# A change to a kernel

A Trainium2 kernel in Tile for eight cores. Each change is traced through the code before it is run; then its result is given, and at the end why.

## The kernel

This version passes the check below. Parts that the changes do not touch are left out, as marked.

~~~python
import concourse.bass as bass
import concourse.tile as tile
from concourse import mybir
from concourse.libnrt import CoreAddress, get_dma_mask_from_physical, logical_to_physical_core_id
F32 = mybir.dt.float32
BF = mybir.dt.bfloat16
F16 = mybir.dt.float16
I32 = mybir.dt.int32
A = mybir.AluOpType
ACT = mybir.ActivationFunctionType
AX = mybir.AxisListType
ENG = mybir.EngineType
SH = ("core_a", "core_b", "hbm")
E_, C_ = 14, 32
NH = E_ * C_
NX = 4
def input_shard_spec():
    return {"x": (SH, None, None), "ctx_1024": (SH, None, None)}
def kernel(tc, ins, outs):
    nc = tc.nc
    with (
        tc.sbuf_pool(name="const", bufs=1) as cp,
        tc.sbuf_pool(name="work", bufs=2) as wp,
        tc.psum_pool(name="sm", bufs=4) as ps,
    ):
        mine = cp.tile([128, 4, 256], BF, name="mine")
        with tc.manual_schedule():
            compute(tc, ins, mine, cp, wp, ps)
        gather_out(tc, outs[0], mine, cp)
def gather_out(tc, out, mine, cp):
    nc = tc.nc
    every = cp.tile([128, 4, 8, 256], BF, name="every")
# ... lines 33 to 49 left out
def load_ids(nc, xidi, engine):
    return nc.values_load_multi_w_load_instructions(xidi[0:1, 0:NX], engines=[engine], min_val=0, max_val=E_ - 1, skip_runtime_bounds_check_because="a count of experts clamped to 13")[1]
def compute(tc, ins, mine, cp, wp, ps):
    nc = tc.nc
    V, S, T, G = nc.vector, nc.scalar, nc.tensor, nc.gpsimd
    xs = cp.tile([128, 4, 256], BF, name="xs")
    cs = cp.tile([128, 4, 256], BF, name="cs")
    wn = {nm: cp.tile([128, 2, 256], BF, name="wn_" + nm) for nm in ("wq", "wk", "wv", "dense")}
    def wload(eng, nm):
        eng.dma_start(out=wn[nm][:], in_=ins[f"L0_xattn_{nm}_w"][:, :].rearrange("(c p) i -> p c i", p=128))
    def bload(eng, dst, nm, b):
        eng.dma_start(out=dst[:, b : b + 2, :], in_=ins[nm][b : b + 2, :, :].rearrange("b p d -> p b d"))
    bcb = cp.tile([128, 2, 2], BF, name="bcb")
    rw = cp.tile([128, 2, E_], BF, name="rw")
    gg = cp.tile([128, 2], BF, name="gg")
    bdc = cp.tile([128, 2], BF, name="bdc")
    bdr = cp.tile([128, 256], BF, name="bdr")
    b1s = cp.tile([128, 512], BF, name="b1s")
    b2s = cp.tile([128, 256], BF, name="b2s")
    w1s = cp.tile([128, E_, 2, 512], BF, name="w1s")
    w2s = cp.tile([128, E_, 4, 256], BF, name="w2s")
    def load1(e):
        nc.sync.dma_start(out=w1s[:, e : e + 2], in_=ins["L0_ffn_w1"][e : e + 2].rearrange("e (k p) f -> p e k f", p=128))
    def load2(e):
        nc.sync.dma_start(out=w2s[:, e : e + 2], in_=ins["L0_ffn_w2"][e : e + 2].rearrange("e (k p) d -> p e k d", p=128))
# ... lines 75 to 101 left out
    xn = cp.tile([128, 4, 256], BF, name="xn")
    xnT = [cp.tile([128, 2, 256], BF, name="xnT%d" % h) for h in range(2)]
    xT = [cp.tile([128, 2, 256], BF, name="xT%d" % h) for h in range(2)]
    cT = [cp.tile([128, 2, 256], BF, name="cT%d" % h) for h in range(2)]
    mv = cp.tile([128, 4, 2], F32, name="mv")
    sts = cp.tile([128, 4, 6], F32, name="sts")
    rs1 = cp.tile([128, 4], F32, name="rs1")
    tg = cp.tile([128, 2], F32, name="tg")
    wT = {nm: cp.tile([128, 2, 256], BF, name="wT_" + nm) for nm in ("wk", "wv")}
    pm = cp.tile([128, 1], F32, name="pm")
    rwc = cp.tile([128, 2, E_], F32, name="rwc")
    rhl = cp.tile([128, 2, 2, E_], BF, name="rhl")
    KT = [cp.tile([128, 2, 256], BF, name="KT%d" % h) for h in range(2)]
    wqm = [cp.tile([128, 2, 2, 4, 2, 16], BF, name="wqm%d" % hh) for hh in range(2)]
    Qm = [[cp.tile([128, 2, 256], BF, name="Qm%d%d" % (h, hh)) for hh in range(2)] for h in range(2)]
    et = [cp.tile([128, 2, 16], F32, name="et%d" % h) for h in range(2)]
    Ve = [cp.tile([128, 2, 16, 17], BF, name="Ve%d" % h) for h in range(2)]
    x1 = cp.tile([128, 4, 256 + E_], F32, name="x1")
    OT = [cp.tile([128, 2, 128], BF, name="OT%d" % b) for b in range(4)]
    OH = cp.tile([128, 4, E_], BF, name="OH")
    lm = cp.tile([128, 4, E_], F32, name="lm")
    mx = cp.tile([128, 4], F32, name="mx")
    slot = cp.tile([128, 4], F32, name="slot")
    hN = cp.tile([128, 4, 256], BF, name="hN")
    mv2 = cp.tile([128, 4, 2], F32, name="mv2")
    st2 = cp.tile([128, 4, 6], F32, name="st2")
    rs2 = cp.tile([128, 4], F32, name="rs2")
    wt_ = cp.tile([128, 4], F32, name="wt_")
    nmr = cp.tile([128, 4], F32, name="nmr")
    P = cp.tile([128, 4, NH + 128], BF, name="P")
    wdr = cp.tile([128, 2, 256 + E_], BF, name="wdr")
    e0t = cp.tile([128, 1], BF, name="e0t")
    bdt = cp.tile([128, 2], BF, name="bdt")
    pes, rps, ops, dps, ons, otps, kps, qps, vps = {}, {}, {}, {}, {}, {}, {}, {}, {}
    ones = cp.tile([128, 512], BF, name="ones")
    V.memset(ones[:, 0:128], 1.0)
    V.memset(ones[:, 128:512], 1.0)
    eps = cp.tile([128, 1], F32, name="eps")
    V.memset(eps[:], 1e-5)
    nmean = cp.tile([128, 128], BF, name="nmean")
# ... lines 142 to 148 left out
    ident = cp.tile([128, 128], BF, name="ident")
    G.affine_select(out=ident[:], in_=ones[:, 0:128], pattern=[[1, 128]], compare_op=A.is_equal, fill=0.0, base=0, channel_multiplier=-1)
# ... lines 151 to 153 left out
    warm = pb.tile([128, 512], F32, name="warm", tag="big")
    for i in range(5):
        T.matmul(warm[:], lhsT=ones[:, 0:128], rhs=ones[:], start=True, stop=True)
    pi = cp.tile([128, 1], I32, name="pi")
    pim = cp.tile([128, 2], I32, name="pim")
    G.iota(pi[:], pattern=[[0, 1]], base=0, channel_multiplier=1)
    hsel = cp.tile([128, 8], BF, name="hsel")
    G.affine_select(out=hsel[:], in_=ones[:, 0:8], pattern=[[-16, 8]], compare_op=A.is_ge, fill=0.0, base=0, channel_multiplier=1)
    G.affine_select(out=hsel[:], in_=hsel[:], pattern=[[16, 8]], compare_op=A.is_ge, fill=0.0, base=15, channel_multiplier=-1)
    bqh = cp.tile([128, 2, 16], BF, name="bqh")
    G.memset(bqh[:], 0.0)
    ustr = cp.tile([128, 128], BF, name="ustr")
    G.affine_select(out=ustr[:], in_=ones[:, 0:128], pattern=[[1, 128]], compare_op=A.is_gt, fill=0.0, base=0, channel_multiplier=-1)
    tri = cp.tile([128, 128], BF, name="tri")
    G.affine_select(out=tri[:], in_=ones[:, 0:128], pattern=[[1, 128]], compare_op=A.is_ge, fill=0.0, base=0, channel_multiplier=-1)
    crow = cp.tile([128, 256 + E_], BF, name="crow")
    G.memset(crow[:], 0.0)
    e0 = cp.tile([128, 1], BF, name="e0")
    G.memset(e0[:], 0.0)
    G.memset(e0[0:1, :], 1.0)
    base = cp.tile([128, E_], BF, name="base")
    G.memset(base[:], 0.0)
    G.iota(base[0:1, :], pattern=[[256, E_]], base=-6144, channel_multiplier=0, allow_small_or_imprecise_dtypes=True)
    big = cp.tile([128, 128], BF, name="big")
    G.tensor_scalar(out=big[:], in0=ident[:], scalar1=4096.0, scalar2=None, op0=A.mult)
    iot = cp.tile([128, E_, C_], F16, name="iot")
    G.iota(iot[:], pattern=[[256, E_], [1, C_]], base=-2048, channel_multiplier=0, allow_small_or_imprecise_dtypes=True)
    EI = cp.tile([128, E_, C_], BF, name="EI")
    iop = cp.tile([128, 3], F32, name="iop")
    kv = cp.tile([128, NX, E_], F32, name="kv")
    ev = cp.tile([128, NX, E_], F32, name="ev")
    rv = cp.tile([128, NX, C_], F32, name="rv")
    k32 = cp.tile([128, NX], F32, name="k32")
    RB = cp.tile([128, 2, 2, 128], F16, name="RB")
    ovc = cp.tile([128, 4], F32, name="ovc")
    ovb = cp.tile([128, 2], BF, name="ovb")
    identh = cp.tile([128, 128], F16, name="identh")
    thr = cp.tile([128, 15], F32, name="thr")
    U2 = cp.tile([128, 3, E_], BF, name="U2")
    E3 = cp.tile([128, 2, 128], BF, name="E3")
    w1x = cp.tile([128, NX, 2, 512], BF, name="w1x")
    w2x = cp.tile([128, NX, 4, 256], BF, name="w2x")
    def moe_consts():
        G.memset(EI[:], 1.0)
        for q in range(4):
            G.affine_select(out=EI[32 * q : 32 * q + 32], in_=EI[32 * q : 32 * q + 32], pattern=[[1, E_], [0, C_]], compare_op=A.is_equal, fill=0.0, base=0, channel_multiplier=-1)
        G.tensor_copy(identh[:], ident[:])
        G.tensor_copy(E3[:, :, 0:64], EI[:, 12:14, :].rearrange("p e c -> p (e c)").unsqueeze(1).to_broadcast([128, 2, 64]))
    moe_consts()
    for c in range(2):
        G.tensor_tensor(out=bqh[:, c, 8 * c : 8 * c + 8], in0=hsel[:], in1=bcb[:, 0, c : c + 1].to_broadcast([128, 8]), op=A.mult)
    G.iota(thr[:], pattern=[[C_, 15]], base=0, channel_multiplier=0, allow_small_or_imprecise_dtypes=True)
    for i, op in enumerate((A.is_gt, A.is_ge, A.is_equal)):
        G.affine_select(out=U2[:, i], in_=ones[:, 0:E_], pattern=[[1, E_]], compare_op=op, fill=0.0, base=0, channel_multiplier=-1)
# ... lines 208 to 215 left out
    def transp(src, b):
        pt = ps.tile([128, 2, 256], BF, name="pt_in", tag="sm")
        for j in range(2):
            for c in range(2):
                T.transpose(pt[:, c, j * 128 : j * 128 + 128], src[:, b + j, c * 128 : c * 128 + 128], ident[:])
        return pt
    def wtransp(w):
        pt = ps.tile([128, 2, 256], BF, name="pt_w", tag="sm")
        for ic in range(2):
            for oc in range(2):
                T.transpose(pt[:, ic, oc * 128 : oc * 128 + 128], w[:, oc, ic * 128 : ic * 128 + 128], ident[:])
        return pt
    def stats(b):
        V.bn_stats(sts[:, b, :], xs[:, b, :])
    def aggr(b):
        V.bn_aggr(mv[:, b, :], sts[:, b, :])
    def norm1(b):
        V.tensor_scalar(out=xn[:, b, :], in0=xs[:, b, :], scalar1=mv[:, b, 0:1], scalar2=rs1[:, b : b + 1], op0=A.subtract, op1=A.mult)
    def rstd1(b):
        S.activation(rs1[:, b : b + 2], mv[:, b : b + 2, 1], ACT.Ln, bias=eps[:])
        S.activation(rs1[:, b : b + 2], rs1[:, b : b + 2], ACT.Exp, scale=-0.5)
    def project(nm, src, h, dst):
        dst[h] = ps.tile([128, 2, 256], F32, name=nm, tag="sm")
        for c in range(2):
            for ic in range(2):
                T.matmul(dst[h][:, c, :], lhsT=wT[nm][:, ic, c * 128 : c * 128 + 128], rhs=src[h][:, ic, :], start=c == 0 and ic == 0, stop=c == 1 and ic == 1)
    def queries(h):
        qps[h] = [ps.tile([128, 2, 256], F32, name="qp", tag="sm") for _ in range(2)]
        for hh in range(2):
            for c in range(2):
                for ic in range(2):
                    T.matmul(qps[h][hh][:, c, :], lhsT=wqm[hh][:, ic, c].rearrange("p g a d -> p (g a d)"), rhs=xnT[h][:, ic, :], start=c == 0 and ic == 0, stop=c == 1 and ic == 1)
    def values(h):
        vps[h] = ps.tile([128, 2, 256], F32, name="vp", tag="sm")
        for j in range(2):
            b = 2 * h + j
            for ic in range(2):
                T.matmul(vps[h][:, j, :], lhsT=cT[h][:, ic, j * 128 : j * 128 + 128], rhs=wT["wv"][:, ic, :], start=j == 0 and ic == 0, stop=j == 1 and ic == 1)
    tps = {}
    def key_factor(h):
        tps[h] = ps.tile([128, 2, 16], F32, name="tp", tag="sm")
        for j in range(2):
            b = 2 * h + j
            for c in range(2):
                T.matmul(tps[h][:, j, :], lhsT=KT[h][:, c, j * 128 : j * 128 + 128], rhs=bqh[:, c, :], start=j == 0 and c == 0, stop=j == 1 and c == 1)
    def key_exp(h):
        S.activation(et[h][:], tps[h][:], ACT.Exp, scale=0.25)
    def vext(h):
        V.tensor_tensor(out=Ve[h][:, :, :, 0:16], in0=vps[h][:].rearrange("p j (h d) -> p j h d", h=16), in1=et[h][:].unsqueeze(3).to_broadcast([128, 2, 16, 16]), op=A.mult)
        V.tensor_copy(Ve[h][:, :, :, 16], et[h][:])
    def scores(i):
        b, half = divmod(i, 2)
        sp = pb.tile([128, 2, 4, 128], F32, name="sp", tag="big")
# ... lines 269 to 279 left out
        pe = wp.tile([128, 8, 128], BF, name="pe", bufs=6)
# ... lines 281 to 284 left out
    def mask(i):
        V.tensor_tensor(out=pes[i][:], in0=pes[i][:], in1=tri[:].unsqueeze(1).to_broadcast([128, 8, 128]), op=A.mult)
    def pv(i):
        b, half = divmod(i, 2)
        if half == 0:
            ops[b] = ps.tile([128, 16, 17], F32, name="op_", tag="sm")
        pe = pes[i]
        for j in range(2):
            for c in range(2):
                for hh in range(2):
                    h = c * 8 + (2 * half + j) * 2 + hh
                    T.matmul(ops[b][:, h, :], lhsT=pe[:, j * 4 + c * 2 + hh, :], rhs=Ve[b // 2][:, b % 2, h, :], start=True, stop=True)
    rcs = cp.tile([128, 4, 16], F32, name="rcs")
    def denom(b):
        V.reciprocal(rcs[:, b, :], ops[b][:, :, 16])
    def heads_scale(b):
        On = wp.tile([128, 16, 16], BF, name="On")
        V.tensor_tensor(out=On[:], in0=ops[b][:, :, 0:16], in1=rcs[:, b, :].unsqueeze(2).to_broadcast([128, 16, 16]), op=A.mult)
        ons[b] = On
    def heads_out(b):
        denom(b)
        heads_scale(b)
    def heads_T(b):
        otp = ps.tile([128, 2, 128], BF, name="otp", tag="sm")
        Onf = ons[b][:].rearrange("p h d -> p (h d)")
        for c in range(2):
            T.transpose(otp[:, c, :], Onf[:, c * 128 : c * 128 + 128], ident[:])
        otps[b] = otp
    def heads_evac(b):
        S.copy(OT[b][:], otps[b][:]) if b > 0 else V.tensor_copy(OT[b][:], otps[b][:])
    def dense_pre(b):
        dp = ps.tile([128, 256 + E_], F32, name="dp", tag="sm") if b == 0 else ps2.tile([128, 256 + E_], F32, name="dp", tag="sm2")
        dps[b] = dp
        T.matmul(dp[:], lhsT=ones[:, 0:128], rhs=crow[:], start=True, stop=False)
        T.matmul(dp[:, 0:256], lhsT=ident[:], rhs=xs[:, b, :], start=False, stop=False)
        for c in range(2):
            T.matmul(dp[:, 256:], lhsT=xT[b // 2][:, c, 128 * (b % 2) : 128 * (b % 2) + 128], rhs=rhl[:, 0, c, :], start=False, stop=False)
            T.matmul(dp[:, 256:], lhsT=xT[b // 2][:, c, 128 * (b % 2) : 128 * (b % 2) + 128], rhs=rhl[:, 1, c, :], start=False, stop=False)
    def dense(b):
        dp = dps[b]
        for c in range(2):
            T.matmul(dp[:], lhsT=OT[b][:, c, :], rhs=wdr[:, c, :], start=False, stop=c == 1)
    def top1(b):
        V.reduce_max(mx[:, b : b + 1], dps[b][:, 256:], axis=AX.X)
    def onehot(b):
        V.tensor_scalar(out=OH[:, b, :], in0=dps[b][:, 256:], scalar1=mx[:, b : b + 1], scalar2=None, op0=A.is_equal)
    def stats2(b):
        V.bn_stats(st2[:, b, :], dps[b][:, 0:256])
    def aggr2(b):
        V.bn_aggr(mv2[:, b, :], st2[:, b, :])
    def rstd2(b, n=1):
        S.activation(rs2[:, b : b + n], mv2[:, b : b + n, 1], ACT.Ln, bias=eps[:])
        S.activation(rs2[:, b : b + n], rs2[:, b : b + n], ACT.Exp, scale=-0.5)
    def nmr2(b):
        G.tensor_scalar(out=nmr[:, b : b + 1], in0=mv2[:, b, 0:1], scalar1=rs2[:, b : b + 1], scalar2=-1.0, op0=A.mult, op1=A.mult)
    def norm2(b, eng):
        if eng is S:
            S.activation(hN[:, b, :], x1[:, b, 0:256], ACT.Identity, scale=rs2[:, b : b + 1], bias=nmr[:, b : b + 1])
        else:
            eng.tensor_scalar(out=hN[:, b, :], in0=x1[:, b, 0:256], scalar1=mv2[:, b, 0:1], scalar2=rs2[:, b : b + 1], op0=A.subtract, op1=A.mult)
    def keep(b):
        S.copy(x1[:, b, :], dps[b][:])
    def rank(b):
        rp = ps2.tile([128, E_], F32, name="rp", tag="rp", bufs=1) if b < 3 else ps2.tile([128, E_], F32, name="rp", tag="sm2", bufs=3)
        T.matmul(rp[:], lhsT=ones[:, 0:128], rhs=base[:], start=True, stop=False)
        if b % 2:
            T.matmul(rp[:], lhsT=ones[:, 0:128], rhs=OH[:, b - 1, :], start=False, stop=False)
        T.matmul(rp[:], lhsT=big[:], rhs=OH[:, b, :], start=False, stop=False)
        T.matmul(rp[:], lhsT=ustr[:], rhs=OH[:, b, :], start=False, stop=True)
        rps[b] = rp
    def slots(b):
        V.reduce_max(slot[:, b : b + 1], rps[b][:], axis=AX.X)
    def place(b, eng):
        eng.tensor_scalar(out=P[:, b, 0:NH], in0=iot[:].rearrange("p e c -> p (e c)"), scalar1=slot[:, b : b + 1], scalar2=None, op0=A.is_equal)
    sbc = cp.tile([128, 512], F16, name="sbc")
    Xg = cp.tile([128, 2, 2, 512], BF, name="Xg")
    def gps2():
        return [ps.tile([128, NH], F32, name="gp", tag="sm") for _ in range(2)]
    def warm_up(t, n):
        T.matmul(t[:, 0:n], lhsT=ones[:, 0:128], rhs=ones[:, 0:n], start=True, stop=True)
    def gather(gps, b):
        for c in range(2):
            T.matmul(gps[c][:], lhsT=hN[:, b, c * 128 : c * 128 + 128], rhs=P[:, b, 0:NH], start=b % 2 == 0, stop=b % 2 == 1)
    def spill_counts(cn):
        for h in range(2):
            for b in (2 * h, 2 * h + 1):
                T.matmul(cn[0:E_, h : h + 1], lhsT=OH[:, b, :], rhs=ones[:, 0:1], start=b == 0, stop=b == 3)
    def spill_blocks(cn):
        V.tensor_scalar(out=ovc[0:E_, 0:2], in0=cn[0:E_, 0:2], scalar1=float(C_), scalar2=0.0, op0=A.subtract, op1=A.max)
        V.tensor_tensor(out=ovc[0:E_, 2:3], in0=ovc[0:E_, 0:1], in1=ovc[0:E_, 1:2], op=A.add)
        tj = wp.tile([128, 15], F32, name="tj")
        V.tensor_scalar(out=tj[0:E_, :], in0=thr[0:E_, :], scalar1=ovc[0:E_, 2:3], scalar2=None, op0=A.is_lt, op1=A.add, accum_out=ovc[0:E_, 3:4])
        V.tensor_copy(ovb[0:E_, 1:2], ovc[0:E_, 0:1])
        V.tensor_copy(ovb[0:E_, 0:1], ovc[0:E_, 3:4])
    def spill_prefix(cxp):
        T.matmul(cxp[:, 0, :], lhsT=ovb[:, 0:1].to_broadcast([128, 128]), rhs=U2[:, 1, :], start=True, stop=False)
        T.matmul(cxp[:, 1, :], lhsT=ovb[:, 1:2].to_broadcast([128, 128]), rhs=U2[:, 2, :], start=False, stop=True)
    V.tensor_scalar(out=pim[:, 1:2], in0=pi[:], scalar1=31, scalar2=None, op0=A.bitwise_and)
    V.tensor_copy(pm[:], pim[:, 1:2])
    V.memset(ovb[:], 0.0)
    stats(0)
    stats(1)
    aggr(0)
    aggr(1)
    rstd1(0)
    stats(2)
    stats(3)
    ptk = wtransp(wn["wk"])
    S.copy(wT["wk"][:], ptk[:])
# ... lines 394 to 424 left out
    rsum = ps.tile([128, E_], F32, name="rsum", tag="sm")
    T.matmul(rsum[:], lhsT=nmean[:], rhs=rw[:, 0, :], start=True, stop=False)
    T.matmul(rsum[:], lhsT=nmean[:], rhs=rw[:, 1, :], start=False, stop=True)
    V.tensor_tensor(out=rwc[:], in0=rw[:], in1=rsum[:].unsqueeze(1).to_broadcast([128, 2, E_]), op=A.add)
    V.tensor_scalar(out=tg[:], in0=tg[:], scalar1=1.0, scalar2=None, op0=A.add)
    scores(2)
    S.copy(KT[1][:], kps[1][:])
# ... lines 432 to 436 left out
    vext(0)
    V.scalar_tensor_tensor(out=iop[:], in0=pm[:].to_broadcast([128, 3]), scalar=-7.0, in1=iop[:], op0=A.mult, op1=A.add)
    V.tensor_copy(rhl[:, 0], rwc[:])
    V.reciprocal(tg[:], tg[:])
    V.tensor_tensor(out=rhl[:, 1], in0=rwc[:], in1=rhl[:, 0], op=A.subtract)
    V.tensor_scalar(out=tg[:], in0=tg[:], scalar1=-2.0, scalar2=1.0, op0=A.mult, op1=A.add)
    V.tensor_scalar(out=e0t[:], in0=e0[:], scalar1=tg[:, 0:1], scalar2=None, op0=A.mult)
    V.tensor_scalar(out=bdt[:], in0=bdc[:], scalar1=tg[:, 0:1], scalar2=None, op0=A.mult)
    scores(4)
    key_factor(1)
    key_exp(1)
    ptd = wtransp(wn["dense"])
    V.tensor_scalar(out=wdr[:, :, 0:256], in0=ptd[:], scalar1=tg[:, 0:1], scalar2=None, op0=A.mult)
    values(1)
    pv(0)
    wrp = ps.tile([128, 2, E_], F32, name="wrp", tag="sm")
    for ic in range(2):
        for oc in range(2):
            T.matmul(wrp[:, ic, :], lhsT=wn["dense"][:, oc, ic * 128 : ic * 128 + 128], rhs=rhl[:, 0, oc, :], start=(ic == 0 and oc == 0), stop=(ic == 1 and oc == 1))
    V.tensor_scalar(out=wdr[:, :, 256:], in0=wrp[:], scalar1=tg[:, 0:1], scalar2=None, op0=A.mult)
    vext(1)
    scores(5)
# ... lines 459 to 461 left out
    crp = ps.tile([1, 256 + E_], F32, name="crp", tag="sm")
# ... lines 463 to 475 left out
    scores(7)
    pbc.__exit__(None, None, None)
    ps2c = tc.psum_pool(name="sm2", bufs=3)
    ps2 = ps2c.__enter__()
    pv(3)
    heads_out(1)
# ... lines 482 to 525 left out
    onehot(2)
    V.scalar_tensor_tensor(out=nmr[:, 1:2], in0=mv2[:, 1, 0:1], scalar=-1.0, in1=rs2[:, 1:2], op0=A.mult, op1=A.mult)
    onehot(3)
    norm2(1, S)
# ... lines 530 to 538 left out
    gather(gpa, 0)
    aggr2(2)
    aggr2(3)
    slots(2)
    slots(3)
    rstd2(2, 2)
    place(2, V)
    place(3, V)
    keep(3)
    gather(gpa, 1)
    S.copy(Xg[:, 0, 0, 0:NH], gpa[0][:])
    S.copy(Xg[:, 1, 0, 0:NH], gpa[1][:])
    G.tensor_tensor(out=lm[:], in0=x1[:, :, 256:], in1=mx[:].unsqueeze(2).to_broadcast([128, 4, E_]), op=A.subtract)
    G.tensor_tensor(out=lm[:], in0=lm[:], in1=rs2[:].unsqueeze(2).to_broadcast([128, 4, E_]), op=A.mult)
    okt = cp.tile([128, 256], BF, name="okt")
    for i, (t, lo, hi) in enumerate(((rcs[:].rearrange("p b h -> p (b h)"), 1e-25, 1e13), (et[0][:].rearrange("p b h -> p (b h)"), 1e-17, 1e17), (et[1][:].rearrange("p b h -> p (b h)"), 1e-17, 1e17))):
        n, o = (64, 0) if i == 0 else (32, 128 + 64 * (i - 1))
        G.tensor_scalar(out=okt[:, o : o + n], in0=t, scalar1=lo, scalar2=None, op0=A.is_ge)
        G.tensor_scalar(out=okt[:, o + n : o + 2 * n], in0=t, scalar1=hi, scalar2=None, op0=A.is_le)
    cn = ps2.tile([128, 64], F32, name="cn", tag="rp", bufs=1)
    cxp = cn[:, 8 : 8 + 2 * E_].rearrange("p (i e) -> p i e", i=2)
    spill_counts(cn)
    norm2(2, V)
    norm2(3, V)
    S.activation(lm[:], lm[:], ACT.Exp)
    S.preload_act_table_set("gelu_and_others")
    spill_blocks(cn)
    sloth = cp.tile([128, 4], F16, name="sloth")
    V.tensor_copy(sloth[:], slot[:])
    warm_up(gpb[0], 448)
    gather(gpb, 2)
    gather(gpb, 3)
    spill_prefix(cxp)
    bp = ps2.tile([128, 512], F32, name="bp", tag="sm2", bufs=3)
    for b in range(4):
        T.matmul(bp[:, b * 128 : b * 128 + 128], lhsT=sloth[:, b : b + 1].to_broadcast([128, 128]), rhs=identh[:], start=b == 0, stop=b == 3)
    V.tensor_copy(Xg[:, 0, 1, 0:NH], gpb[0][:])
    V.tensor_copy(Xg[:, 1, 1, 0:NH], gpb[1][:])
    S.copy(sbc[:], bp[:])
    HT = cp.tile([128, 4, 2, 512], BF, name="HT")
    BUFS = {"sm": (ps, 4), "sm2": (ps2, 3), "rp": (ps2, 1)}
    def bank(tag, shape, name):
        pool, n = BUFS[tag]
        return pool.tile(shape, F32, name=name, tag=tag, bufs=n)
    def bias1(lo, hi, tags):
        n = (hi - lo) * C_
        hps = [bank(t, [128, 2, n], "hp") for t in tags]
        for m in range(4):
            T.matmul(hps[m][:], lhsT=b1s[32 * m : 32 * m + 32, m * 128 : m * 128 + 128], rhs=EI[32 * m : 32 * m + 32, lo:hi, :].rearrange("p e c -> p (e c)").unsqueeze(1).to_broadcast([32, 2, n]), start=True, stop=False)
        return hps
    def mlp1(hps, m, lo, hi):
        for e in range(lo, hi):
            for k in range(2):
                T.matmul(hps[m][:, :, (e - lo) * C_ : (e - lo + 1) * C_], lhsT=w1s[:, e, k, m * 128 : m * 128 + 128], rhs=Xg[:, k, :, e * C_ : e * C_ + C_], start=False, stop=(k == 1 and e == hi - 1))
        S.activation(HT[:, m, :, lo * C_ : hi * C_], hps[m][:], ACT.Gelu)
    def mlp1x():
        hp = bank("sm", [128, 4, 2, 64], "hpx")
        for m in range(4):
            T.matmul(hp[:, m], lhsT=b1s[0:32, m * 128 : m * 128 + 128], rhs=E3[0:32, :, 64:128], start=m == 0, stop=False)
        for x in range(NX):
            h, s = divmod(x, 2)
            for m in range(4):
                for k in range(2):
                    T.matmul(
                        hp[:, m, h, s * C_ : s * C_ + C_],
                        lhsT=w1x[:, x, k, m * 128 : m * 128 + 128],
                        rhs=Xg[:, k, h, NH + s * C_ : NH + s * C_ + C_],
                        start=False,
                        stop=(m == 3 and x == NX - 1 and k == 1),
                    )
        S.activation(HT[:, :, :, NH:].rearrange("p m h s -> p (m h) s"), hp[:].rearrange("p m h s -> p (m h) s"), ACT.Gelu)
    order = [(0, 0), (0, 1), (0, 2), (1, 0), (0, 3), (1, 3), (1, 1), (1, 2)]
    tiles_of = {0: (0, 1, 2, 4, 5), 1: (3, 4, 5, 6, 7)}
    PT = cp.tile([128, 8, 512], BF, name="PT")
    iopx = cp.tile([128, 4], F32, name="iopx")
    Ys = cp.tile([128, 8, 256], BF, name="Ys")
    def pt_tile(eng, i):
        h, j = order[i]
        if j < 3:
            sl = slice(256 * h, 256 * h + 256)
            eng.tensor_scalar(out=PT[:, i, sl], in0=sbc[:, sl], scalar1=iop[:, j : j + 1], scalar2=None, op0=A.is_equal)
        else:
            for t in range(2):
                sl = slice(256 * t, 256 * t + 256)
                eng.tensor_scalar(out=PT[:, i, sl], in0=sbc[:, sl], scalar1=iopx[:, 2 * t + h : 2 * t + h + 1], scalar2=None, op0=A.is_equal)
    def mlp2(i):
        yp = yps[i // 2]
        h, j = order[i]
        for m in range(4):
            for a in range(4):
                e = 4 * j + a
                w = w2s[:, e, m, :] if e < E_ else w2x[:, 2 * h + e - E_, m, :]
                T.matmul(yp[a * 32 : a * 32 + 32, i % 2, :], lhsT=HT[:, m, h, e * C_ : e * C_ + C_], rhs=w, start=False, stop=(m == 3 and i % 2 == 1))
    def bias2():
        for r in range(2):
            for q in range(4):
                h, j = order[2 * q + r]
                lhsT = EI[32 * q : 32 * q + 32, 4 * j : 4 * j + 4, :].rearrange("p e c -> p (e c)") if j < 3 else E3[32 * q : 32 * q + 32, h, :]
                T.matmul(yps[q][:, r, :], lhsT=lhsT, rhs=b2s[32 * q : 32 * q + 32, :], start=r == 0, stop=False)
    def unperm(b):
        up = bank("sm", [128, 256], "up")
        ts = tiles_of[b // 2]
        for i in ts:
            T.matmul(up[:], lhsT=PT[:, i, b * 128 : b * 128 + 128], rhs=Ys[:, i, :], start=i == ts[0], stop=i == ts[-1])
        V.scalar_tensor_tensor(out=mine[:, b, :], in0=up[:], scalar=wt_[:, b : b + 1], in1=x1[:, b, 0:256], op0=A.mult, op1=A.add)
    def yevac(eng, q):
        o, i_ = Ys[:, 2 * q : 2 * q + 2, :], yps[q][:]
        if eng is S:
            S.copy(o, i_)
        else:
            V.tensor_copy(o, i_)
    def bc14(x):
        return x.unsqueeze(1).to_broadcast([128, NX, E_])
    le = cp.tile([128, NX, E_], F32, name="le")
    le2 = cp.tile([128, NX, E_], F32, name="le2")
    xid = cp.tile([128, NX], F32, name="xid")
    xidi = cp.tile([1, NX], I32, name="xidi")
    pre = cp.tile([128, NX], F32, name="pre")
    ova = cp.tile([128, NX], F32, name="ova")
    x256 = cp.tile([128, NX], F32, name="x256")
    nxt = cp.tile([1, 1], F32, name="nxt")
    off = cp.tile([128, NX, C_], F32, name="off")
    inv = cp.tile([128, NX, C_], F32, name="inv")
    def bcC(x):
        return x.unsqueeze(2).to_broadcast([128, NX, C_])
    def rcode(h):
        return RB[:, h, :, 64:128].rearrange("p t (s c) -> p t s c", s=2)
    def spill_ids():
        V.tensor_tensor(out=le[:], in0=bc14(cxp[:, 0, :]), in1=kv[:], op=A.is_le)
        V.reduce_sum(xid[:], le[:], axis=AX.X)
        V.tensor_copy(nxt[:], cxp[0:1, 0, E_ - 1 : E_])
        V.tensor_tensor(out=le2[:], in0=le[:], in1=bc14(cxp[:, 0, :]), op=A.mult)
        V.tensor_scalar(out=xidi[:], in0=xid[0:1, :], scalar1=float(E_ - 1), scalar2=None, op0=A.min)
    def spill_codes():
        V.tensor_tensor(out=le[:], in0=ev[:], in1=xid[:].unsqueeze(2).to_broadcast([128, NX, E_]), op=A.is_equal)
        V.reduce_max(pre[:], le2[:], axis=AX.X)
        V.tensor_tensor(out=le[:], in0=le[:], in1=bc14(cxp[:, 1, :]), op=A.mult)
        V.scalar_tensor_tensor(out=pre[:], in0=pre[:], scalar=-float(C_), in1=k32[:], op0=A.mult, op1=A.add)
        V.reduce_sum(ova[:], le[:], axis=AX.X)
        V.tensor_scalar(out=x256[:], in0=xid[:], scalar1=256.0, scalar2=float(C_ - 2048), op0=A.mult, op1=A.add)
        V.tensor_tensor(out=ova[:], in0=pre[:], in1=ova[:], op=A.subtract)
        V.tensor_tensor(out=pre[:], in0=pre[:], in1=x256[:], op=A.add)
        V.tensor_tensor(out=off[:], in0=rv[:], in1=bcC(ova[:]), op=A.add)
        V.tensor_tensor(out=x256[:], in0=x256[:], in1=ova[:], op=A.add)
        V.tensor_tensor(out=rcode(0), in0=ts(rv[:]), in1=ts(bcC(pre[:])), op=A.add)
        V.tensor_scalar(out=inv[:], in0=off[:], scalar1=0.0, scalar2=8192.0, op0=A.is_lt, op1=A.mult)
        V.tensor_tensor(out=off[:], in0=rv[:], in1=bcC(x256[:]), op=A.add)
        spill_place(0)
        V.tensor_tensor(out=rcode(1), in0=ts(off[:]), in1=ts(inv[:]), op=A.add)
        spill_place(1)
        spill_place(2)
        spill_place(3)
    def ts(x):
        return x.rearrange("p (t s) c -> p t s c", t=2)
    def spill_place(b):
        V.tensor_scalar(out=P[:, b, NH:].rearrange("p (t s) -> p t s", t=2), in0=RB[:, b // 2, :, 64:128], scalar1=slot[:, b : b + 1], scalar2=None, op0=A.is_equal)
    def spill_gather():
        xp = bank("sm", [128, 2, 128], "xp")
        for c in range(2):
            for b in range(4):
                T.matmul(xp[:, c, :], lhsT=hN[:, b, c * 128 : c * 128 + 128], rhs=P[:, b, NH:], start=(c == 0 and b == 0), stop=(c == 1 and b == 3))
        return xp
    def spill_w(eng, dst, src, ids, k):
        eng.tensor_copy(dst[:, k], src[:, bass.ds(ids[k], 1)].rearrange("p a k f -> p (a k) f"))
    def fill(shape, dt, name):
        return cp.tile(shape, dt, name="f_" + name)
    Qf, Kf, Vf = Xg, w1x[:, 1], w1x[:, 2].rearrange("p k (b d) -> p (k b) d", b=2)
    hT, w1f, w2f, Hf = w1x[:, 3], w1x[:, 0], w2x[:, 0], HT[:, :, 0, :]
    x21, x22, x23 = (w2x[:, i].rearrange("p m d -> p (m d)") for i in (1, 2, 3))
    sel, pf = x21[:, 0:512], x21[:, 512:1024].rearrange("p (h k) -> p h k", h=4)
# ... lines 709 to 717 left out
    def plain():
        V.reduce_sum(bqm[:], bqh[:].rearrange("p c (g a) -> p a c g", a=2), axis=AX.X)
        for h in range(2):
            sl = slice(256 * h, 256 * h + 256)
            for hh in range(2):
                V.tensor_tensor(out=Qf[:, hh, :, sl], in0=Qm[h][hh][:], in1=bqm[:, hh, :].unsqueeze(2).to_broadcast([128, 2, 256]), op=A.add)
            V.tensor_copy(Kf[:, :, sl], KT[h][:])
            vp = bank("sm", [128, 2, 256], "fv")
            for j in range(2):
                for ic in range(2):
                    T.matmul(vp[:, j, :], lhsT=cT[h][:, ic, j * 128 : j * 128 + 128], rhs=wT["wv"][:, ic, :], start=j + ic == 0, stop=j + ic == 2)
            V.tensor_copy(Vf[:, 2 * h : 2 * h + 2, :], vp[:])
        G.memset(negm[:], 0.0)
        G.affine_select(out=negm[:], in_=negm[:], pattern=[[-1, 128]], compare_op=A.is_ge, fill=-1e9, base=0, channel_multiplier=1)
        G.iota(rev[:], pattern=[[-1, E_]], base=E_, channel_multiplier=0, allow_small_or_imprecise_dtypes=True)
        with tc.For_i(0, 4) as b:
            plain_batch(b)
        V.memset(ec[:], 0.0)
        with tc.For_i(0, E_) as e:
            plain_expert(e)
        V.memset(wt_[:], 0.0)
        G.memset(HT[:], 0.0)
        G.memset(Ys[:], 0.0)
    def plain_batch(b):
        V.tensor_copy(Kb, Kf[:, :, bass.ds(b * 128, 128)])
# ... lines 743 to 746 left out
        for q in range(4):
            sq = bank("sm", [128, 4, 128], "fs")
            r = slice(32 * q, 32 * q + 32)
            for c in range(2):
                for hh in range(2):
                    T.matmul(sq[:, 2 * c + hh, :], lhsT=Qb[r, hh, c, :], rhs=Kb[r, c, :], start=True, stop=True)
            V.scalar_tensor_tensor(out=sf[:], in0=sq[:], scalar=0.25, in1=negm[:].unsqueeze(1).to_broadcast([128, 4, 128]), op0=A.mult, op1=A.add)
            V.reduce_max(m4[:], sf[:], axis=AX.X)
            V.tensor_tensor(out=sf[:], in0=sf[:], in1=m4[:].unsqueeze(2).to_broadcast([128, 4, 128]), op=A.subtract)
            S.activation(sf[:], sf[:], ACT.Exp)
            V.reduce_sum(s4[:], sf[:], axis=AX.X)
            V.reciprocal(s4[:], s4[:])
            V.tensor_tensor(out=pf, in0=sf[:], in1=s4[:].unsqueeze(2).to_broadcast([128, 4, 128]), op=A.mult)
            tp = ps.tile([128, 4, 128], BF, name="ft", tag="sm")
            for i in range(4):
                T.transpose(tp[:, i, :], pf[:, i, :], ident[:])
            V.tensor_copy(pT, tp[:])
            of = bank("sm", [128, 2, 2, 16], "fo")
            for c in range(2):
                for hh in range(2):
                    h = 8 * c + 2 * q + hh
                    T.matmul(of[:, c, hh, :], lhsT=pT[:, 2 * c + hh, :], rhs=Vb[:, 16 * h : 16 * h + 16], start=True, stop=True)
            V.tensor_copy(Of[:, :, q].rearrange("p c a d -> p c (a d)"), of[:].rearrange("p c a d -> p c (a d)"))
        for src, dst in ((Of[:].rearrange("p c q a d -> p (c q a d)"), OTf), (xb, xTf)):
            tp = ps.tile([128, 2, 128], BF, name="ft", tag="sm")
            for c in range(2):
                T.transpose(tp[:, c, :], src[:, c * 128 : c * 128 + 128], ident[:])
            V.tensor_copy(dst[:], tp[:])
        dp = bank("sm", [128, 256 + E_], "fd")
        T.matmul(dp[:], lhsT=ones[:, 0:128], rhs=crow[:], start=True, stop=False)
        T.matmul(dp[:, 0:256], lhsT=ident[:], rhs=xb, start=False, stop=False)
        for c in range(2):
            for i in range(2):
                T.matmul(dp[:, 256:], lhsT=xTf[:, c, :], rhs=rhl[:, i, c, :], start=False, stop=False)
            T.matmul(dp[:], lhsT=OTf[:, c, :], rhs=wdr[:, c, :], start=False, stop=c == 1)
        V.tensor_copy(x1[:, bass.ds(b, 1), 0:256].rearrange("p a d -> p (a d)"), dp[:, 0:256])
        V.reduce_max(c1[:, 0:1], dp[:, 256:], axis=AX.X)
        V.scalar_tensor_tensor(out=c14[:], in0=dp[:, 256:], scalar=c1[:, 0:1], in1=rev[:], op0=A.is_equal, op1=A.mult)
        V.reduce_max(c1[:, 1:2], c14[:], axis=AX.X)
        V.tensor_scalar(out=idf[:, bass.ds(b, 1)], in0=c1[:, 1:2], scalar1=-1.0, scalar2=float(E_), op0=A.mult, op1=A.add)
        V.bn_stats(bst[:], dp[:, 0:256])
        V.bn_aggr(c1[:, 2:4], bst[:])
        S.activation(c1[:, 4:5], c1[:, 3:4], ACT.Ln, bias=eps[:])
        S.activation(c1[:, 4:5], c1[:, 4:5], ACT.Exp, scale=-0.5)
        V.tensor_scalar(out=hf, in0=dp[:, 0:256], scalar1=c1[:, 2:3], scalar2=c1[:, 4:5], op0=A.subtract, op1=A.mult)
        V.tensor_scalar(out=e14[:], in0=dp[:, 256:], scalar1=c1[:, 0:1], scalar2=c1[:, 4:5], op0=A.subtract, op1=A.mult)
        S.activation(e14[:], e14[:], ACT.Exp)
        V.reduce_sum(c1[:, 5:6], e14[:], axis=AX.X)
        V.reciprocal(c1[:, 5:6], c1[:, 5:6])
        V.tensor_scalar(out=wf[:, bass.ds(b, 1)], in0=c1[:, 5:6], scalar1=tg[:, 1:2], scalar2=None, op0=A.mult)
        tp = ps.tile([128, 2, 128], BF, name="ft", tag="sm")
        for c in range(2):
            T.transpose(tp[:, c, :], hf[:, c * 128 : c * 128 + 128], ident[:])
        V.tensor_copy(hT[:, :, bass.ds(b * 128, 128)], tp[:])
    def plain_expert(e):
        G.tensor_copy(w1f, w1s[:, bass.ds(e, 1)].rearrange("p a k f -> p (a k) f"))
        G.tensor_copy(w2f, w2s[:, bass.ds(e, 1)].rearrange("p a k f -> p (a k) f"))
        V.tensor_scalar(out=sel, in0=pm[:].to_broadcast([128, 512]), scalar1=ec[:], scalar2=None, op0=A.is_equal)
        V.tensor_scalar(out=mk[:], in0=idf[:], scalar1=ec[:], scalar2=None, op0=A.is_equal)
        V.tensor_tensor(out=mk[:], in0=mk[:], in1=wf[:], op=A.mult)
        V.tensor_scalar(out=ec[:], in0=ec[:], scalar1=1.0, scalar2=None, op0=A.add)
        for m in range(4):
            hp = bank("sm", [128, 512], "fh")
            T.matmul(hp[:], lhsT=b1s[0:32, m * 128 : m * 128 + 128], rhs=sel[0:32, :], start=True, stop=False)
            for k in range(2):
                T.matmul(hp[:], lhsT=w1f[:, k, m * 128 : m * 128 + 128], rhs=hT[:, k, :], start=False, stop=k == 1)
            S.activation(Hf[:, m, :], hp[:], ACT.Gelu)
        for b in range(4):
            yp = bank("sm", [128, 256], "fy")
            T.matmul(yp[:], lhsT=sel[0:32, 0:128], rhs=b2s[0:32, :], start=True, stop=False)
            for m in range(4):
                T.matmul(yp[:], lhsT=Hf[:, m, b * 128 : b * 128 + 128], rhs=w2f[:, m, :], start=False, stop=m == 3)
            V.scalar_tensor_tensor(out=x1[:, b, 0:256], in0=yp[:], scalar=mk[:, b : b + 1], in1=x1[:, b, 0:256], op0=A.mult, op1=A.add)
    h1 = bias1(0, 8, ("sm2", "sm2", "sm", "sm"))
    mlp1(h1, 0, 0, 8)
    mlp1(h1, 1, 0, 8)
    spill_ids()
    xg_ = load_ids(nc, xidi, ENG.Pool)
    for k in range(2):
        spill_w(G, w1x, w1s, xg_, k)
    spill_codes()
    mlp1(h1, 2, 0, 8)
    mlp1(h1, 3, 0, 8)
    for h in range(2):
        G.tensor_scalar(out=E3[:, h, 64:128], in0=xid[:, 2 * h : 2 * h + 2].unsqueeze(2).to_broadcast([128, 2, C_]), scalar1=pm[:], scalar2=None, op0=A.is_equal)
    spill_w(G, w2x, w2s, xg_, 0)
    spill_w(G, w2x, w2s, xg_, 1)
    xv_ = load_ids(nc, xidi, ENG.DVE)
    for k in range(2, 4):
        spill_w(V, w1x, w1s, xv_, k)
    h2 = bias1(8, 14, ("sm", "sm", "sm2", "rp"))
    for m in range(4):
        mlp1(h2, m, 8, 14)
    xp = spill_gather()
    V.tensor_copy(Xg[:, :, :, NH:].rearrange("p c h s -> p (c h) s"), xp[:].rearrange("p c (h s) -> p (c h) s", h=2))
    ixp = bank("sm", [128, 4], "ixp")
    for t in range(2):
        for h in range(2):
            T.matmul(ixp[:, 2 * t + h : 2 * t + h + 1], lhsT=RB[0:1, t, h, :], rhs=identh[0:1, 0:1], start=t + h == 0, stop=t + h == 2)
    okp = bank("sm", [1, 312], "okp")
    T.matmul(okp[:, 0:256], lhsT=ones[:, 0:1], rhs=okt[:], start=True, stop=False)
    T.matmul(okp[:, 256:312], lhsT=ones[:, 0:1], rhs=OH[:].rearrange("p b e -> p (b e)"), start=False, stop=True)
    xs_ = load_ids(nc, xidi, ENG.Activation)
    for k in range(2, 4):
        S.copy(w2x[:, k], w2s[:, bass.ds(xs_[k], 1)].rearrange("p a k f -> p (a k) f"))
    yps = [bank(t, [128, 2, 256], "yp") for t in ("sm2", "sm2", "sm2", "rp")]
    bias2()
    for i in range(3):
        pt_tile(V, i)
    V.tensor_copy(iopx[:], ixp[:])
    fl = cp.tile([1, 4], F32, name="fl")
    flagi = cp.tile([1, 1], I32, name="flagi")
    V.reduce_sum(fl[:, 0:1], okp[:, 0:256], axis=AX.X)
    V.reduce_sum(fl[:, 1:2], okp[:, 256:312], axis=AX.X)
    V.tensor_scalar(out=fl[:, 2:3], in0=nxt[:], scalar1=float(NX), scalar2=None, op0=A.is_gt)
    V.scalar_tensor_tensor(out=fl[:, 2:3], in0=fl[:, 0:1], scalar=32768.0, in1=fl[:, 2:3], op0=A.not_equal, op1=A.add)
    V.scalar_tensor_tensor(out=flagi[:], in0=fl[:, 1:2], scalar=512.0, in1=fl[:, 2:3], op0=A.not_equal, op1=A.add)
    for i in range(2):
        mlp2(i)
    mlp1x()
    flag = nc.values_load(flagi[0:1, 0:1], min_val=0, max_val=3, skip_runtime_bounds_check_because="a sum of three comparisons")
    yevac(S, 0)
    pt_tile(G, 3)
    pt_tile(G, 6)
    pt_tile(G, 7)
    V.reduce_sum(wt_[:], lm[:], axis=AX.X)
    V.reciprocal(wt_[:], wt_[:])
    V.tensor_scalar(out=wt_[:], in0=wt_[:], scalar1=tg[:, 1:2], scalar2=None, op0=A.mult)
    pt_tile(V, 4)
    pt_tile(V, 5)
    mlp2(2)
    mlp2(4)
    mlp2(5)
    yevac(S, 2)
    mlp2(3)
    yevac(V, 1)
    with tc.If(flag != 0):
        plain()
    unperm(0)
    unperm(1)
    mlp2(6)
    mlp2(7)
    yevac(S, 3)
    unperm(2)
    unperm(3)
    ps2c.__exit__(None, None, None)
~~~

## The check

Each version is built for the chip and then run in the instruction-level simulator with its race detector on. The run must end, and the outputs must be finite and agree with the reference within bounds. A version can fail by a data race, a semaphore race, a deadlock, NaN or inf, wrong values, a read of memory that it has not written, or a refusal by the build. The simulator fills memory that was never written with NaN and refuses most reads of bytes that still belong to an earlier tile. Tile gives a tile its slot at its first write; tiles of one tag take their slots in the order in which the code first writes them, while other ready work may be reordered; a deadlock over slots is found when the kernel is built.

## Change 1, to the kernel above

~~~diff
--- before.py
+++ after.py
@@ -548,14 +548,16 @@
     gather(gpa, 1)
     S.copy(Xg[:, 0, 0, 0:NH], gpa[0][:])
     S.copy(Xg[:, 1, 0, 0:NH], gpa[1][:])
-    G.tensor_tensor(out=lm[:], in0=x1[:, :, 256:], in1=mx[:].unsqueeze(2).to_broadcast([128, 4, E_]), op=A.subtract)
-    G.tensor_tensor(out=lm[:], in0=lm[:], in1=rs2[:].unsqueeze(2).to_broadcast([128, 4, E_]), op=A.mult)
     okt = cp.tile([128, 256], BF, name="okt")
     for i, (t, lo, hi) in enumerate(((rcs[:].rearrange("p b h -> p (b h)"), 1e-25, 1e13), (et[0][:].rearrange("p b h -> p (b h)"), 1e-17, 1e17), (et[1][:].rearrange("p b h -> p (b h)"), 1e-17, 1e17))):
         n, o = (64, 0) if i == 0 else (32, 128 + 64 * (i - 1))
         G.tensor_scalar(out=okt[:, o : o + n], in0=t, scalar1=lo, scalar2=None, op0=A.is_ge)
         G.tensor_scalar(out=okt[:, o + n : o + 2 * n], in0=t, scalar1=hi, scalar2=None, op0=A.is_le)
-    cn = ps2.tile([128, 64], F32, name="cn", tag="rp", bufs=1)
+    for n in (128, 64, 32):
+        G.tensor_tensor(out=okt[:, 0:n], in0=okt[:, 0:n], in1=okt[:, n : 2 * n], op=A.add)
+    G.tensor_tensor(out=lm[:], in0=x1[:, :, 256:], in1=mx[:].unsqueeze(2).to_broadcast([128, 4, E_]), op=A.subtract)
+    G.tensor_tensor(out=lm[:], in0=lm[:], in1=rs2[:].unsqueeze(2).to_broadcast([128, 4, E_]), op=A.mult)
+    cn = ps2.tile([128, 136], F32, name="cn", tag="rp", bufs=1)
     cxp = cn[:, 8 : 8 + 2 * E_].rearrange("p (i e) -> p i e", i=2)
     spill_counts(cn)
     norm2(2, V)
@@ -569,6 +571,8 @@
     gather(gpb, 2)
     gather(gpb, 3)
     spill_prefix(cxp)
+    T.matmul(cn[0:1, 40:72], lhsT=ones[:, 0:1], rhs=okt[:, 0:32], start=False, stop=False)
+    T.matmul(cn[0:1, 72:128], lhsT=ones[:, 0:1], rhs=OH[:].rearrange("p b e -> p (b e)"), start=False, stop=True)
     bp = ps2.tile([128, 512], F32, name="bp", tag="sm2", bufs=3)
     for b in range(4):
         T.matmul(bp[:, b * 128 : b * 128 + 128], lhsT=sloth[:, b : b + 1].to_broadcast([128, 128]), rhs=identh[:], start=b == 0, stop=b == 3)
@@ -608,7 +612,8 @@
                     )
         S.activation(HT[:, :, :, NH:].rearrange("p m h s -> p (m h) s"), hp[:].rearrange("p m h s -> p (m h) s"), ACT.Gelu)
     order = [(0, 0), (0, 1), (0, 2), (1, 0), (0, 3), (1, 3), (1, 1), (1, 2)]
-    tiles_of = {0: (0, 1, 2, 4, 5), 1: (3, 4, 5, 6, 7)}
+    bank_of = [(0, 0), (0, 1), (1, 0), (3, 0), (2, 0), (2, 1), (3, 1), (4, 0)]
+    last_of = (1, 2, 5, 6, 7)
     PT = cp.tile([128, 8, 512], BF, name="PT")
     iopx = cp.tile([128, 4], F32, name="iopx")
     Ys = cp.tile([128, 8, 256], BF, name="Ys")
@@ -622,27 +627,27 @@
                 sl = slice(256 * t, 256 * t + 256)
                 eng.tensor_scalar(out=PT[:, i, sl], in0=sbc[:, sl], scalar1=iopx[:, 2 * t + h : 2 * t + h + 1], scalar2=None, op0=A.is_equal)
     def mlp2(i):
-        yp = yps[i // 2]
+        q, r = bank_of[i]
         h, j = order[i]
         for m in range(4):
             for a in range(4):
                 e = 4 * j + a
                 w = w2s[:, e, m, :] if e < E_ else w2x[:, 2 * h + e - E_, m, :]
-                T.matmul(yp[a * 32 : a * 32 + 32, i % 2, :], lhsT=HT[:, m, h, e * C_ : e * C_ + C_], rhs=w, start=False, stop=(m == 3 and i % 2 == 1))
-    def bias2():
-        for r in range(2):
-            for q in range(4):
-                h, j = order[2 * q + r]
-                lhsT = EI[32 * q : 32 * q + 32, 4 * j : 4 * j + 4, :].rearrange("p e c -> p (e c)") if j < 3 else E3[32 * q : 32 * q + 32, h, :]
-                T.matmul(yps[q][:, r, :], lhsT=lhsT, rhs=b2s[32 * q : 32 * q + 32, :], start=r == 0, stop=False)
-    def unperm(b):
-        up = bank("sm", [128, 256], "up")
-        ts = tiles_of[b // 2]
-        for i in ts:
-            T.matmul(up[:], lhsT=PT[:, i, b * 128 : b * 128 + 128], rhs=Ys[:, i, :], start=i == ts[0], stop=i == ts[-1])
-        V.scalar_tensor_tensor(out=mine[:, b, :], in0=up[:], scalar=wt_[:, b : b + 1], in1=x1[:, b, 0:256], op0=A.mult, op1=A.add)
-    def yevac(eng, q):
-        o, i_ = Ys[:, 2 * q : 2 * q + 2, :], yps[q][:]
+                T.matmul(yps[q][a * 32 : a * 32 + 32, r, :], lhsT=HT[:, m, h, e * C_ : e * C_ + C_], rhs=w, start=False, stop=(m == 3 and i in last_of))
+    def bias2(part):
+        for i, r in ((0, 0), (2, 32), (4, 64), (3, 96), (1, 0), (5, 64), (6, 96)) if part == 0 else ((7, 32),):
+            q, z = bank_of[i]
+            h, j = order[i]
+            lhsT = EI[r : r + 32, 4 * j : 4 * j + 4, :].rearrange("p e c -> p (e c)") if j < 3 else E3[r : r + 32, h, :]
+            T.matmul(yps[q][:, z, :], lhsT=lhsT, rhs=b2s[r : r + 32, :], start=z == 0, stop=False)
+    def unperm(b, tiles, first, last):
+        for i in tiles:
+            T.matmul(ups[b][:], lhsT=PT[:, i, b * 128 : b * 128 + 128], rhs=Ys[:, i, :], start=first and i == tiles[0], stop=last and i == tiles[-1])
+        if last:
+            V.scalar_tensor_tensor(out=mine[:, b, :], in0=ups[b][:], scalar=wt_[:, b : b + 1], in1=x1[:, b, 0:256], op0=A.mult, op1=A.add)
+    def yevac(eng, i, lo, hi):
+        st = 3 if (lo, hi) == (3, 7) else 1
+        o, i_ = Ys[:, lo:hi:st, :], yps[bank_of[i][0]][:, 0 : 1 if hi - lo == 1 else 2, :]
         if eng is S:
             S.copy(o, i_)
         else:
@@ -817,6 +822,11 @@
             for m in range(4):
                 T.matmul(yp[:], lhsT=Hf[:, m, b * 128 : b * 128 + 128], rhs=w2f[:, m, :], start=False, stop=m == 3)
             V.scalar_tensor_tensor(out=x1[:, b, 0:256], in0=yp[:], scalar=mk[:, b : b + 1], in1=x1[:, b, 0:256], op0=A.mult, op1=A.add)
+    fl = cp.tile([1, 4], F32, name="fl")
+    flagi = cp.tile([1, 1], I32, name="flagi")
+    def flag_sums():
+        V.reduce_sum(fl[:, 0:1], cn[0:1, 40:72], axis=AX.X)
+        V.reduce_sum(fl[:, 1:2], cn[0:1, 72:128], axis=AX.X)
     h1 = bias1(0, 8, ("sm2", "sm2", "sm", "sm"))
     mlp1(h1, 0, 0, 8)
     mlp1(h1, 1, 0, 8)
@@ -834,6 +844,10 @@
     xv_ = load_ids(nc, xidi, ENG.DVE)
     for k in range(2, 4):
         spill_w(V, w1x, w1s, xv_, k)
+    flag_sums()
+    V.tensor_scalar(out=fl[:, 2:3], in0=nxt[:], scalar1=float(NX), scalar2=None, op0=A.is_gt)
+    V.scalar_tensor_tensor(out=fl[:, 2:3], in0=fl[:, 0:1], scalar=32768.0, in1=fl[:, 2:3], op0=A.not_equal, op1=A.add)
+    V.scalar_tensor_tensor(out=flagi[:], in0=fl[:, 1:2], scalar=512.0, in1=fl[:, 2:3], op0=A.not_equal, op1=A.add)
     h2 = bias1(8, 14, ("sm", "sm", "sm2", "rp"))
     for m in range(4):
         mlp1(h2, m, 8, 14)
@@ -843,50 +857,46 @@
     for t in range(2):
         for h in range(2):
             T.matmul(ixp[:, 2 * t + h : 2 * t + h + 1], lhsT=RB[0:1, t, h, :], rhs=identh[0:1, 0:1], start=t + h == 0, stop=t + h == 2)
-    okp = bank("sm", [1, 312], "okp")
-    T.matmul(okp[:, 0:256], lhsT=ones[:, 0:1], rhs=okt[:], start=True, stop=False)
-    T.matmul(okp[:, 256:312], lhsT=ones[:, 0:1], rhs=OH[:].rearrange("p b e -> p (b e)"), start=False, stop=True)
     xs_ = load_ids(nc, xidi, ENG.Activation)
     for k in range(2, 4):
         S.copy(w2x[:, k], w2s[:, bass.ds(xs_[k], 1)].rearrange("p a k f -> p (a k) f"))
     yps = [bank(t, [128, 2, 256], "yp") for t in ("sm2", "sm2", "sm2", "rp")]
-    bias2()
+    bias2(0)
     for i in range(3):
         pt_tile(V, i)
     V.tensor_copy(iopx[:], ixp[:])
-    fl = cp.tile([1, 4], F32, name="fl")
-    flagi = cp.tile([1, 1], I32, name="flagi")
-    V.reduce_sum(fl[:, 0:1], okp[:, 0:256], axis=AX.X)
-    V.reduce_sum(fl[:, 1:2], okp[:, 256:312], axis=AX.X)
-    V.tensor_scalar(out=fl[:, 2:3], in0=nxt[:], scalar1=float(NX), scalar2=None, op0=A.is_gt)
-    V.scalar_tensor_tensor(out=fl[:, 2:3], in0=fl[:, 0:1], scalar=32768.0, in1=fl[:, 2:3], op0=A.not_equal, op1=A.add)
-    V.scalar_tensor_tensor(out=flagi[:], in0=fl[:, 1:2], scalar=512.0, in1=fl[:, 2:3], op0=A.not_equal, op1=A.add)
     for i in range(2):
         mlp2(i)
     mlp1x()
-    flag = nc.values_load(flagi[0:1, 0:1], min_val=0, max_val=3, skip_runtime_bounds_check_because="a sum of three comparisons")
-    yevac(S, 0)
+    yps.append(bank("sm", [128, 2, 256], "yp"))
+    yevac(S, 0, 0, 2)
+    pt_tile(V, 4)
+    pt_tile(V, 5)
     pt_tile(G, 3)
     pt_tile(G, 6)
     pt_tile(G, 7)
     V.reduce_sum(wt_[:], lm[:], axis=AX.X)
     V.reciprocal(wt_[:], wt_[:])
     V.tensor_scalar(out=wt_[:], in0=wt_[:], scalar1=tg[:, 1:2], scalar2=None, op0=A.mult)
-    pt_tile(V, 4)
-    pt_tile(V, 5)
+    flag = nc.values_load(flagi[0:1, 0:1], min_val=0, max_val=3, skip_runtime_bounds_check_because="a sum of three comparisons")
+    bias2(1)
     mlp2(2)
+    yevac(V, 2, 2, 3)
     mlp2(4)
     mlp2(5)
-    yevac(S, 2)
-    mlp2(3)
-    yevac(V, 1)
+    yevac(S, 4, 4, 6)
     with tc.If(flag != 0):
         plain()
-    unperm(0)
-    unperm(1)
+    ups = [bank("sm", [128, 256], "up") for _ in range(2)] + [bank("sm2", [128, 256], "up") for _ in range(2)]
+    for ts_ in ((0, 1, 2), (4, 5)):
+        for b in range(2):
+            unperm(b, ts_, ts_[0] == 0, ts_[0] == 4)
+    mlp2(3)
     mlp2(6)
+    yevac(S, 3, 3, 7)
     mlp2(7)
-    yevac(S, 3)
-    unperm(2)
-    unperm(3)
+    yevac(V, 7, 7, 8)
+    for ts_ in ((4, 5, 3, 6), (7,)):
+        for b in range(2, 4):
+            unperm(b, ts_, ts_[0] == 4, ts_[0] == 7)
     ps2c.__exit__(None, None, None)
~~~

### Trace

1. Hunks in order.
- Hunk 1: the two `lm` ops on GpSimd move behind the `okt` compares; three in-place folds of `okt` are added; `cn` (tag "rp", bufs=1) grows from 64 to 136 columns.
- Hunk 2: two matmuls write `cn[0:1, 40:72]` and `cn[0:1, 72:128]`.
- Hunk 3: `tiles_of` becomes `bank_of` and `last_of`.
- is followed by Hunk 4: `mlp2`, `bias2`, `unperm` and `yevac` are rewritten around `bank_of`, row groups and tile lists.
- Hunk 5: `fl`, `flagi` and `flag_sums` appear earlier.
- Hunk 6: the flag arithmetic moves before `h2`.
- Hunk 7: `okp` goes; a fifth `yps` bank (tag "sm") and four `ups` banks (two "sm", two "sm2") come; `mlp2(3)` moves behind the `If`; the flag load moves later.

2. `for n in (128, 64, 32)`: do the folds keep the sum? n=128 adds columns 0:128 and 128:256, n=64 adds 0:64 and 64:128, n=32 adds 0:32 and 32:64. Each surviving column holds at most 8, exact in BF16. The sum over 32 columns and 128 partitions is 32·128·8 = 32768, the constant in `scalar=32768.0`. `out` equals `in0` exactly and `in1` is disjoint. Every operand is SBUF, legal for GpSimd, and each core stays on its own partitions. All 256 columns are written first: i=0 gives 0:128, i=1 gives 128:192, i=2 gives 192:256.

3. `lm` after `okt`: `S.activation(lm[:], lm[:], ACT.Exp)` still follows in program order, and Tile orders it behind the GpSimd writes. Nothing in the folds needs later Scalar or Tensor work, so no cycle arises.

4. `cn` at 136 columns is 544 bytes, inside one 2 KiB bank. `cxp` spans 8:36, and the new ranges are 40:72 (32 columns) and 72:128 (56 = 4·14). They are disjoint and in bounds.

5. What do the `start=False` matmuls into `cn[0:1, 40:...]` find? `spill_counts` starts at column 0 in quadrant 0. Then `T.matmul(cxp[:, 0, :], ..., start=True, stop=False)` writes 128 partitions. By the Trainium skill's PSUM page, a first matmul clears the written bits of the whole 2 KiB bank in every quadrant it writes. Columns 40:128 are therefore clear, and each new matmul hits its columns once, so by that page it overwrites. No stale data and no NaN is added. The preceding `stop=True` on `cxp[:, 1, :]` does not change the bits on that page.

6. Does clearing the bank hurt `cn[:, 0:2]`? `spill_blocks` reads those counts before it makes `ovb`, which is the operand of `spill_prefix`; only bits are cleared, not data. The new matmuls also share a bank with Vector reads of `cxp`, but `spill_ids` comes later in the code and Tile serialises same-bank accesses of two engines.

7. `flag_sums` reads `cn[0:1, 40:72]` and `72:128`, partition 0 only, which is exactly what was written. It stands before `bias1(8, 14, ("sm", "sm", "sm2", "rp"))`, whose fourth bank is the next "rp" tile. That first write must await the Vector reads, and those need only `cn` matmuls already issued and preceding Vector work. No slot cycle. `nxt` comes from `spill_ids`, earlier on Vector. `flagi` precedes `nc.values_load`.

8. `bias2(0)`: pairs run (0,r0)→bank 0 z0, (2,32)→bank 1 z0, (4,64)→bank 2 z0, (3,96)→bank 3 z0, (1,0)→bank 0 z1, (5,64)→bank 2 z1, (6,96)→bank 3 z1. Each z=1 follows its bank's start. Do two row tiles meet in one bank, a hazard of the PSUM page? Bank 0 has rows 0 and 0, bank 2 has 64 and 64, bank 3 has 96 and 96, and banks 1 and 4 have one each. No.

9. Are the operands valid at the new rows? Tile 3 moves from row 32 to 96 and tile 7 from 96 to 32. `EI` gets the same diagonal in each of its four quadrants. Tiles 4 and 5 keep row 64 with `E3`. `b2s` loading is left out; earlier code contracted all 32 rows of each quadrant, and quadrant 32 already served experts 8 to 11. Whether quadrant 96 holds experts 0 to 3 is not printed; no visible line contradicts it.

10. `mlp2`: bank 0 takes tiles 0 and 1, stop at 1; bank 1 tile 2; bank 2 tiles 4 and 5, stop at 5; bank 3 tiles 3 and 6, stop at 6; bank 4 tile 7. That matches `last_of` and the call order 0, 1, 2, 4, 5, 3, 6, 7. Bias comes before each accumulation, bank 4's through `bias2(1)`.

11. `yevac`: (0,0,2) pairs Ys 0,1 with bank 0; (2,2,3) reads only half 0 of bank 1, the half written; (4,4,6) pairs Ys 4,5; (3,3,7) takes `Ys[:, 3:7:3]`, indices 3 and 6, against z0 and z1 of bank 3; (7,7,8) reads half 0 of bank 4. Shapes agree, with two rows against two in the strided case.

12. `unperm`: batches 0 and 1 sum 0,1,2 with start at 0, then 4,5 with stop at 5. Batches 2 and 3 sum 4,5,3,6 with start at 4, then 7 with stop. Those are the old sets. `PT` halves: tiles 0,1,2 fill columns 0:256, tiles 3,6,7 fill 256:512, tiles 4 and 5 both; `iopx` is copied before `pt_tile(V, 4)`. Every read half is written.

13. Slots of "sm" (four): xp, ixp and hpx are drained by Vector and Scalar work before the `If`. `yps[4]` is first written by `bias2(1)` and is live across the `If` until `yevac(V, 7, 7, 8)`. Can `plain()` run with three slots? Its visible bodies hold at most two together, `dp` with the last `ft`, or neighbours released in sequence. Allocation is from freed slots, so the held one need not be taken; part of `plain_batch` is left out. Then `ups[0]` and `ups[1]` take two of three.

14. Slots of "sm2" (three): banks 0, 1 and 2 are evacuated before the `If`, by `yevac(S, 0, 0, 2)`, `yevac(V, 2, 2, 3)` and `yevac(S, 4, 4, 6)`. `ups[2]` and `ups[3]` come after, so slots exist. "rp" holds `yps[3]` until `yevac(S, 3, 3, 7)`, with no later claimant.

15. Flag path: `plain()` zeroes `wt_`, `HT` and `Ys`. Afterwards tiles 3, 6 and 7 produce finite bank contents, and `up` times zero leaves `x1`. Moving `mlp2(3)` behind it is harmless.

16. Weighing: no fault follows from the printed lines. The riskiest new access is the accumulate into `cn[0:1, 40:128]`, whose written bits the `start=True` of `spill_prefix` clears. Remaining doubt sits on the bank held across the `If` and the unprinted `b2s` load. The forecast is that the version should pass.

Verdict before the run: it passes the check (chance of passing: 79 in 100).

### Result

The version deadlocked.

~~~text
concourse.bass_interp.DeadlockException: Deadlock detected!
Tile fv_1214 (needed by I-1209, BassTileConditionalBlock from kernel.py::888) is waiting for a slot of tag 'sm' of pool 'sm' (bufs=4); only 1 of that tag's slots is held (by yp_1139), but this control-flow block can't start until as many are free as its body uses.
If the tiles on a line above must be live at the same time, raise bufs= for their tag or give some of them another tag.
Core 0, ins I-1457, InstMatmult from kernel.py::645 deadlocked waiting for instruction I-1452, InstMemset from kernel.py::745 to complete in instruction I-1457
Core 0, ins I-1457, InstMatmult from kernel.py::645 deadlocked waiting for instruction I-1380, InstMatmult from kernel.py::804 to start in instruction I-1457
Core 0, ins I-1457, InstMatmult from kernel.py::645 deadlocked waiting for instruction I-1209, BassTileConditionalBlock from kernel.py::888 to start in instruction I-1457
Core 0, ins I-1457, InstMatmult from kernel.py::645 deadlocked waiting for instruction I-1224, InstMatmult from kernel.py::733 to start in instruction I-1457
Core 0, ins I-1457, InstMatmult from kernel.py::645 deadlocked waiting for instruction I-1444, InstMatmult from kernel.py::821 to start in instruction I-1457
Core 0, ins I-1458, InstMatmult from kernel.py::645 deadlocked waiting for instruction I-1452, InstMemset from kernel.py::745 to complete in instruction I-1458
Core 0, ins I-1458, InstMatmult from kernel.py::645 deadlocked waiting for instruction I-1457, InstMatmult from kernel.py::645 to start in instruction I-1458
Core 0, ins I-1458, InstMatmult from kernel.py::645 deadlocked waiting for instruction I-1380, InstMatmult from kernel.py::804 to start in instruction I-1458
Core 0, ins I-1458, InstMatmult from kernel.py::645 deadlocked waiting for instruction I-1224, InstMatmult from kernel.py::733 to start in instruction I-1458
Core 0, ins I-1458, InstMatmult from kernel.py::645 deadlocked waiting for instruction I-1444, InstMatmult from
~~~

## Why change 1 failed

Another version passed the same check. Against the failing version (the hunks that bear on the fault; 2 others are left out):

~~~diff
--- before.py
+++ after.py
@@ -868,7 +868,6 @@
     for i in range(2):
         mlp2(i)
     mlp1x()
-    yps.append(bank("sm", [128, 2, 256], "yp"))
     yevac(S, 0, 0, 2)
     pt_tile(V, 4)
     pt_tile(V, 5)
@@ -879,7 +878,6 @@
     V.reciprocal(wt_[:], wt_[:])
     V.tensor_scalar(out=wt_[:], in0=wt_[:], scalar1=tg[:, 1:2], scalar2=None, op0=A.mult)
     flag = nc.values_load(flagi[0:1, 0:1], min_val=0, max_val=3, skip_runtime_bounds_check_because="a sum of three comparisons")
-    bias2(1)
     mlp2(2)
     yevac(V, 2, 2, 3)
     mlp2(4)
@@ -887,10 +885,13 @@
     yevac(S, 4, 4, 6)
     with tc.If(flag != 0):
         plain()
-    ups = [bank("sm", [128, 256], "up") for _ in range(2)] + [bank("sm2", [128, 256], "up") for _ in range(2)]
+    ups = [bank("sm", [128, 256], "up") for _ in range(2)]
     for ts_ in ((0, 1, 2), (4, 5)):
         for b in range(2):
             unperm(b, ts_, ts_[0] == 0, ts_[0] == 4)
+    yps.append(bank("sm2", [128, 2, 256], "yp"))
+    ups += [bank("sm2", [128, 256], "up") for _ in range(2)]
+    bias2(1)
     mlp2(3)
     mlp2(6)
     yevac(S, 3, 3, 7)
~~~

The message names a `yp` tile as holder of the one occupied "sm" slot. That is the fifth `yps` bank, made by `yps.append(bank("sm", [128, 2, 256], "yp"))` and first written by `bias2(1)` before `with tc.If(flag != 0):`. Its last reader, `yevac(V, 7, 7, 8)`, stands after the block, behind `mlp2(7)`, which reads the `HT` that `plain()` clears by `G.memset(HT[:], 0.0)`. So the slot cannot be released until the block has run.

The block's body takes "sm" tiles, `fv` first. The deciding rule comes from the message: the block "can't start until as many are free as its body uses". With `bufs=4` and one slot held, three are free and the body evidently counts four. The block waits for `yp`, and `yp` waits for the block. The matmul I-1457, from line 645, is the one in `unperm`; it waits for memset I-1452, from line 745, which is `G.memset(Ys[:], 0.0)` in `plain()`, and for conditional block I-1209.

The repair drops the `yps.append` and `bias2(1)` before the block and puts both after it, with the bank in "sm2". No "sm" tile then spans the `If`, which cures the cycle. After the block "sm2" serves one `yp` and two `up`, three for three slots. The two `cn` matmuls that the change added have no part in the printed message.

On a chip. The build stops while the instructions are being ordered, so no program exists and nothing reaches a chip.

The trace in hindsight. Step 13 found the right place and closed it wrongly. It saw that `yps[4]` is "live across the `If`" and asked "Can `plain()` run with three slots?", then answered that the bodies "hold at most two together" and that slots come from freed ones. That assumed slots are handed out one by one inside the block. Tile schedules an `If` as a unit, and the message shows it needs its body's slots free before it starts.

The printed code showed both halves: `plain()`, `plain_batch` and `plain_expert` make many more than four "sm" tiles, while `bias2(1)` occupies one of four. The original kernel avoided this: all four `yps` banks were "sm2" or "rp", tags the body's printed lines do not use, and its "sm" tiles written before the block, `okp` and `hpx` included, were last read by work ahead of the block. Holding `yps[3]` in "rp" across the block is harmless for the same reason. Step 16 listed the held bank only as doubt, and its statement that "no fault follows from the printed lines" was false. The other steps' counts hold.

To carry over. When a change makes a tile that the body does not use live across a `tc.If`, check whether the block's body allocates from the same tag: as the message puts it, the block can't start until as many slots are free as its body uses, so peak liveness inside the body does not settle it.
